# A change to a kernel

A Trainium2 kernel in Tile for eight cores. Each change is traced through the code before it is run; then its result is given, and at the end why.

## The reference

~~~python
import numpy as np
import jax
import jax.numpy as jnp
def _softmax(x, axis=-1):
    return jax.nn.softmax(x, axis=axis)
def _gelu(x):
    return jax.nn.gelu(x, approximate=True)
def _silu(x):
    return jax.nn.silu(x)
def _sigmoid(x):
    return jax.nn.sigmoid(x)
def _layernorm(x, axis=-1, eps=1e-05):
    m = jnp.mean(x, axis=axis, keepdims=True)
    v = jnp.var(x, axis=axis, keepdims=True)
    return (x - m) / jnp.sqrt(v + eps)
def _scatter_add(tgt, idx, src, axis=0):
    return tgt.at[idx].add(src)
def _segment_sum(src, seg, n):
    return jax.ops.segment_sum(src, seg, n)
kernel_name = 'mk_adaln_ffn_d1_seqx_r4_ec64cc'
def setup_float32(seed: int=0):
    np.random.seed(seed)
    _w = jnp.asarray
    def _rec_inputs():
        import jax
        import jax.numpy as jnp
        _rk = jax.random.key(0)
        x = -0.000125 + 0.9999 * jax.random.normal(jax.random.fold_in(_rk, 1), (64, 64, 1024), jnp.float32)
        _lenS = 64 - jax.random.randint(jax.random.fold_in(_rk, 7), (64,), 0, max(1, 64 // 4) + 1, jnp.int32)
        _lenS2 = 64 - jax.random.randint(jax.random.fold_in(_rk, 8), (64,), 0, max(1, 64 // 4) + 1, jnp.int32)
        cond_128 = 0.0061147 + 1.02565 * jax.random.normal(jax.random.fold_in(_rk, 11), (64, 128), jnp.float32)
        fside_S_0 = -0.022604 + 0.987366 * jax.random.normal(jax.random.fold_in(_rk, 12), (64,), jnp.float32)
        return (x, cond_128, fside_S_0)
    x, cond_128, fside_S_0 = _rec_inputs()
    def _L0_cond_setup():
        import jax, jax.numpy as jnp
        import numpy as np
        from jax import lax
        N, C_IN, L = (32, 64, 1024)
        C_OUT, K, GROUPS = (64, 9, 4)
        C_DIM, PAD, STRIDE = (128, 4, 1)
        key = jax.random.key(0)
        k1, k2, k3, k4, k5 = jax.random.split(key, 5)
        x = jax.random.normal(k1, (N, C_IN, L), dtype=jnp.float32)
        c = jax.random.normal(k2, (N, C_DIM), dtype=jnp.float32)
        weight = jax.random.normal(k3, (C_OUT, C_IN // GROUPS, K), dtype=jnp.float32)
        c_weight = jax.random.normal(k4, (C_OUT, C_DIM), dtype=jnp.float32)
        bias = jax.random.normal(k5, (C_OUT,), dtype=jnp.float32)
        return {'x': x, 'c': c, 'weight': weight, 'c_weight': c_weight, 'bias': bias}
    _L0_cond_all = _L0_cond_setup()
    _L0_cond_in = {k: v for k, v in _L0_cond_all.items() if k in ('weight', 'c_weight')}
    del _L0_cond_all
    def _L0_ffn_setup():
        import jax, jax.numpy as jnp
        import numpy as np
        B, S, D = (4, 512, 1024)
        NUM_EXPERTS, TOP_K = (3, 2)
        def _expert_outputs(h, w1, b1, w2, b2):
            pre = jnp.einsum('bsd,edf->ebsf', h, w1) + b1[:, None, None, :]
            act = jnp.stack([jnp.tanh(pre[0]), jax.nn.gelu(pre[1], approximate=False), jax.nn.silu(pre[2])])
            return jnp.einsum('ebsf,efd->ebsd', act, w2) + b2[:, None, None, :]
        key = jax.random.key(0)
        ks = jax.random.split(key, 8)
        scale_in = 1.0 / np.sqrt(D)
        scale_gate = 1.0 / np.sqrt(D + 1)
        return {'h': jax.random.normal(ks[0], (B, S, D), dtype=jnp.float32), 'gate_w': jax.random.uniform(ks[1], (D + 1, NUM_EXPERTS), minval=-scale_gate, maxval=scale_gate, dtype=jnp.float32), 'gate_b': jnp.zeros((NUM_EXPERTS,), dtype=jnp.float32), 'w1': jax.random.uniform(ks[2], (NUM_EXPERTS, D, D), minval=-scale_in, maxval=scale_in, dtype=jnp.float32), 'b1': jnp.zeros((NUM_EXPERTS, D), dtype=jnp.float32), 'w2': jax.random.uniform(ks[3], (NUM_EXPERTS, D, D), minval=-scale_in, maxval=scale_in, dtype=jnp.float32), 'b2': jnp.zeros((NUM_EXPERTS, D), dtype=jnp.float32)}
    _L0_ffn_all = _L0_ffn_setup()
    _L0_ffn_in = {k: v for k, v in _L0_ffn_all.items() if k in ('gate_w', 'gate_b', 'w1', 'b1', 'w2', 'b2')}
    del _L0_ffn_all
    return {'x': x, 'cond_128': cond_128, 'fside_S_0': fside_S_0, 'L0_cond_weight': _L0_cond_in['weight'], 'L0_cond_c_weight': _L0_cond_in['c_weight'], 'L0_ffn_gate_w': _L0_ffn_in['gate_w'], 'L0_ffn_gate_b': _L0_ffn_in['gate_b'], 'L0_ffn_w1': _L0_ffn_in['w1'], 'L0_ffn_b1': _L0_ffn_in['b1'], 'L0_ffn_w2': _L0_ffn_in['w2'], 'L0_ffn_b2': _L0_ffn_in['b2']}
def reference_float32(x, cond_128, fside_S_0, L0_cond_weight, L0_cond_c_weight, L0_ffn_gate_w, L0_ffn_gate_b, L0_ffn_w1, L0_ffn_b1, L0_ffn_w2, L0_ffn_b2):
    import jax
    import jax.numpy as jnp
    def _L0_cond_ref(x, c, weight, c_weight, bias):
        import jax, jax.numpy as jnp
        import numpy as np
        from jax import lax
        N, C_IN, L = (32, 64, 1024)
        C_OUT, K, GROUPS = (64, 9, 4)
        C_DIM, PAD, STRIDE = (128, 4, 1)
        out = lax.conv_general_dilated(x, weight, window_strides=(STRIDE,), padding=[(PAD, PAD)], dimension_numbers=('NCH', 'OIH', 'NCH'), feature_group_count=GROUPS)
        ctx = jnp.einsum('nd,od->no', c, c_weight)
        out = out + ctx[:, :, None] + bias[None, :, None]
        return out
    def _L0_ffn_ref(h, gate_w, gate_b, w1, b1, w2, b2):
        import jax, jax.numpy as jnp
        import numpy as np
        B, S, D = (4, 512, 1024)
        NUM_EXPERTS, TOP_K = (3, 2)
        def _expert_outputs(h, w1, b1, w2, b2):
            pre = jnp.einsum('bsd,edf->ebsf', h, w1) + b1[:, None, None, :]
            act = jnp.stack([jnp.tanh(pre[0]), jax.nn.gelu(pre[1], approximate=False), jax.nn.silu(pre[2])])
            return jnp.einsum('ebsf,efd->ebsd', act, w2) + b2[:, None, None, :]
        b, s, d = h.shape
        vision_len = int(s * 0.3)
        text_strength = jnp.mean(jnp.abs(h[:, vision_len:, :]), axis=(1, 2), keepdims=True)
        vision_strength = jnp.mean(jnp.abs(h[:, :vision_len, :]), axis=(1, 2), keepdims=True)
        modality_ratio = text_strength / (vision_strength + 1e-08)
        modality_ratio = jnp.broadcast_to(modality_ratio, (b, s, 1))
        router_input = jnp.concatenate([h, modality_ratio], axis=-1)
        gate_logits = router_input @ gate_w + gate_b
        gate_scores = jax.nn.softmax(gate_logits, axis=-1)
        top_val, top_idx = jax.lax.top_k(gate_scores, TOP_K)
        top_val = top_val / (jnp.sum(top_val, axis=-1, keepdims=True) + 1e-08)
        expert_out = _expert_outputs(h, w1, b1, w2, b2)
        moe_out = jnp.zeros_like(h)
        batch_idx = jnp.arange(b)
        for i in range(TOP_K):
            j = top_idx[:, 0, i]
            out_i = expert_out[j, batch_idx]
            moe_out = moe_out + top_val[..., i:i + 1] * out_i
        return moe_out
    x = x + _L0_ffn_ref(_L0_cond_ref(x, cond_128, L0_cond_weight, L0_cond_c_weight, fside_S_0), L0_ffn_gate_w, L0_ffn_gate_b, L0_ffn_w1, L0_ffn_b1, L0_ffn_w2, L0_ffn_b2)
    return x
_drawn_inputs = setup_float32
def setup_float32(seed=0):
    import zlib
    import numpy as np
    out = dict(_drawn_inputs(seed))
    spreads = {'L0_ffn_gate_b': (0.0, 0.504), 'L0_ffn_b1': (0.0, 0.798), 'L0_ffn_b2': (0.0, 0.1)}
    factors = {}
    for name, (base, spread) in spreads.items():
        noise = np.random.default_rng([zlib.crc32(name.encode()), seed]).standard_normal(out[name].shape)
        drawn = base * np.exp(spread * noise) if base else spread * noise
        out[name] = jnp.asarray(drawn.astype(out[name].dtype))
    for name, factor in factors.items():
        out[name] = (out[name] * factor).astype(out[name].dtype)
    return out
def setup_inputs():
    return {k: jnp.asarray(v).astype(jnp.bfloat16) for k, v in setup_float32(0).items()}
def reference(**inputs):
    out = reference_float32(**{k: v.astype(jnp.float32) for k, v in inputs.items()})
    return jax.tree.map(lambda v: v.astype(jnp.bfloat16), out)
~~~

## The kernel

This version passes the check below.

~~~python
import ml_dtypes
import numpy as np
from concourse import mybir, bass
from concourse.libnrt import TRN2_NUM_CORES_PER_NODE as NODE, PhysicalAddress, get_dma_mask_from_physical, logical_to_physical_core_id
from concourse.kernels.custom_comms.operand import DstId, remote_transfer
from concourse.kernels.custom_comms.mesh import tile_mesh_allgather_device
I32 = mybir.dt.int32
ET = mybir.EngineType
BF = mybir.dt.bfloat16
F32 = mybir.dt.float32
ALU = mybir.AluOpType
ACT = mybir.ActivationFunctionType
AX = mybir.AxisListType
def input_shard_spec():
    ax = ("core_a", "core_b", "hbm")
    return {"x": (ax, None, None), "cond_128": (ax, None)}
def consts():
    c = np.zeros((128, 192), np.float32)
    c[:, 0:128] = np.eye(128)
    k = c[:, 128:]
    k[:, 0:8] = np.arange(8)
    k[:8, 8:16] = np.triu(np.ones((8, 8)), 1)
    k[:, 16:24] = 1
    k[:, 24:33] = [0, 0, 0, 2, 2, 2, 1, 1, 1]
    k[:8, 33] = np.arange(8)
    k[:, 34] = np.arange(128) % 64
    k[:, 35:38] = np.arange(3)
    k[:, 38:46] = [2, 2, 4, 4, 6, 6, 8, 8]
    k[:, 46:50] = [1, 3, 5, 7]
    k[:, 56] = np.arange(128) // 16 % 2 == 0
    k[:, 57] = np.arange(128) // 16 % 2 == 1
    q = np.arange(128) % 32
    k[:, 58] = (q >= 4) & (q < 8)
    k[:, 59] = (q < 4) * 1.0 - k[:, 58]
    k[:, 60:64] = (q < 8)[:, None] & (q[:, None] % 4 == np.arange(4))
    return c.astype(ml_dtypes.bfloat16)
def cores(arm):
    lg = arm.logical % NODE
    ph = lambda q: logical_to_physical_core_id(q, arm.node_id_4, trn_type="TRN2")
    return lg % 8, ph(lg), lambda r: ph(lg - lg % 8 + r)
def kernel(tc, ins, outs):
    nc = tc.nc
    x, cond, cbias = ins["x"], ins["cond_128"], ins["fside_S_0"]
    cw, ccw = ins["L0_cond_weight"], ins["L0_cond_c_weight"]
    gw, gb = ins["L0_ffn_gate_w"], ins["L0_ffn_gate_b"]
    w1, b1, w2, b2 = ins["L0_ffn_w1"], ins["L0_ffn_b1"], ins["L0_ffn_w2"], ins["L0_ffn_b2"]
    out = outs[0]
    const_d = nc.inline_tensor(consts(), name="const_c")
    V = nc.vector
    OK = "the indices are computed in range"
    def load_regs(ap, eng, hi):
        return nc.values_load_multi_w_load_instructions(ap, engines=[eng], min_val=0, max_val=hi, skip_runtime_bounds_check_because=OK)[1]
    man = tc.manual_schedule()
    man.__enter__()
    with tc.sbuf_pool(name="cst", bufs=1) as cst, tc.sbuf_pool(name="wk", bufs=2) as wk:
        w1p_cm = tc.sbuf_pool(name="w1p", bufs=1)
        w1p = w1p_cm.__enter__()
        wn = cst.tile([64, 16, 9], BF, name="wn")
        nc.sync.dma_start(out=wn[:], in_=cw[:, :, :])
        cb = cst.tile([128, 192], BF, name="cb")
        nc.sync.dma_start(out=cb[:], in_=const_d[:])
        ident = cb[:, 0:128]
        xp = cst.tile([128, 4, 1040], BF, name="xp", tag="xp")
        warm = cst.tile([128, 512], BF, name="warm")
        V.memset(warm[:], 0.0)
        ones = cst.tile([128, 1], F32, name="ones")
        V.memset(ones[:], 1.0)
        V.memset(xp[:, :, 0:4], 0.0)
        V.memset(xp[:, :, 1028:1040], 0.0)
        hush = cst.tile([128, 2], F32, name="hush")
        nc.scalar.activation(hush[:, 0:1], ones[:], ACT.Exp)
        for p in range(4):
            nc.sync.dma_start(out=xp[:, p, 4:1028], in_=x[2 * p:2 * p + 2].rearrange("n c l -> (n c) l"))
        ccn = cst.tile([64, 128], BF, name="ccn")
        nc.gpsimd.dma_start(out=ccn[:], in_=ccw[:, :])
        cn = cst.tile([8, 128], BF, name="cn")
        nc.gpsimd.dma_start(out=cn[:], in_=cond[:, :])
        biasb = cst.tile([1, 64], BF, name="biasb")
        nc.gpsimd.dma_start(out=biasb[:], in_=cbias[:].unsqueeze(0))
        gwm = cst.tile([128, 8, 3], BF, name="gwm")
        nc.gpsimd.dma_start(out=gwm[:], in_=gw[0:1024, :].rearrange("(m s) e -> m s e", s=8))
        gwl = cst.tile([128, 3], BF, name="gwl")
        nc.gpsimd.dma_start(out=gwl[:], in_=gw[1024:1025, :].to_broadcast([128, 3]))
        gbb = cst.tile([128, 3], BF, name="gbb")
        nc.gpsimd.dma_start(out=gbb[:], in_=gb[:].unsqueeze(0).to_broadcast([128, 3]))
        W1 = []
        for hf in range(2):
            W1.append(w1p.tile([128, 3, 8, 512], BF, name=f"w1_{hf}"))
            for e in range(3):
                nc.sync.dma_start(out=W1[hf][:, e], in_=w1[e, :, 512 * hf:512 * hf + 512].rearrange("(m s) f -> m s f", s=8))
            if hf == 0:
                b1b = cst.tile([128, 3, 1024], BF, name="b1b")
                nc.sync.dma_start(out=b1b[:], in_=b1[:, :].unsqueeze(0).to_broadcast([128, 3, 1024]))
        hT = cst.tile([128, 8, 8, 64], BF, name="hT", tag="hT")
        h0lo = cst.tile([128, 8, 8], BF, name="h0lo")
        h0f = cst.tile([128, 8, 8], F32, name="h0f")
        A = cst.tile([128, 8, 2], F32, name="A")
        ctx = cst.tile([128, 64], BF, name="ctx")
        ones1 = cst.tile([1, 128], BF, name="ones1")
        cTr = cst.tile([128, 4, 32], BF, name="cTr")
        sel = cst.tile([128, 4, 128], BF, name="sel", tag="at00")
        wr = cst.tile([128, 9, 64], BF, name="wr")
        hs = cst.tile([128, 8, 8, 64], BF, name="hs")
        info = cst.tile([8, 1], F32, name="info")
        infb = cst.tile([8, 18], BF, name="infb")
        ir = cst.tile([1, 3, 8], I32, name="ir")
        ip = cst.tile([1, 4, 2], I32, name="ip")
        ohx = cst.tile([8, 8, 64], BF, name="ohx")
        with tc.psum_pool(name="pa", bufs=1) as pa:
            T = [pa.tile([128, 2, 512], F32, name=f"T{i}") for i in range(4)]
            wa, wb = T[2], T[3]
            def heat(n):
                for _ in range(n):
                    nc.tensor.matmul(T[1][:, 1, :], warm[:, 0:128], warm[:], start=True, stop=True)
            wm = cst.tile([64, 9, 2, 16], BF, name="wm")
            ck = cst.tile([128, 64], F32, name="ck")
            V.tensor_copy(ck[:], cb[:, 128:192])
            for c in range(2):
                V.tensor_scalar(out=wm[:, :, c, :], in0=wn[:].rearrange("o i k -> o k i"), scalar1=ck[0:64, 56 + c:57 + c], scalar2=None, op0=ALU.mult)
            heat(8)
            V.memset(cTr[:], 0.0)
            V.memset(ones1[:], 1.0)
            B = cst.tile([8, 3], F32, name="B")
            M = cst.tile([8, 3], F32, name="M")
            H = cst.tile([8, 2, 4], F32, name="H")
            Lo = cst.tile([8, 3], F32, name="Lo")
            V.memset(B[:], 0.0)
            V.memset(M[:, 0:1], 6.0)
            V.memset(M[:, 2:3], 7.0)
            V.memset(H[:], 0.0)
            od = cst.tile([8, 2, 3, 8], F32, name="od")
            V.memset(od[:], 0.0)
            V.memset(Lo[:], 0.0)
            V.tensor_copy(infb[:, 17:18], ck[0:8, 33:34])
            V.tensor_copy(sel[:], cb[:, 188:192].unsqueeze(2).to_broadcast([128, 4, 128]))
            nc.tensor.matmul(wb[:, 1, 0:64], ccn[:], ident[0:64, 0:64], start=True, stop=True)
            nc.tensor.matmul(wb[:, 1, 64:72], cn[:], ident[0:8, 0:8], start=True, stop=True)
            for k in range(9):
                for r in range(4):
                    ps = T[2 + k // 5][32 * r:32 * r + 32, 0, 64 * (k % 5):64 * (k % 5) + 64]
                    nc.tensor.matmul(ps, wm[:, 8 - k].rearrange("o c i -> o (c i)"), ident[0:64, 0:64], start=True, stop=True, skip_group_check=True, tile_position=(0, 32 * r))
            heat(4)
            V.tensor_copy(wr[:, 0:5, :], wa[:, 0, 0:320].rearrange("p (k c) -> p k c", c=64))
            nc.scalar.copy(wr[:, 5:9, :], wb[:, 0, 0:256].rearrange("p (k c) -> p k c", c=64))
            cwT = cst.tile([128, 64], BF, name="cwT")
            chi = cst.tile([128, 64], BF, name="chi")
            clo = cst.tile([128, 64], F32, name="clo")
            nc.scalar.copy(cwT[:], wb[:, 1, 0:64])
            for h in range(2):
                nc.scalar.copy(cTr[:, h:4:2, 0:8].rearrange("m i (g p) -> m i g p", g=2), wb[:, 1, 64:72].rearrange("m (p i) -> m i p", i=2).unsqueeze(2).to_broadcast([128, 2, 2, 4]))
            def context():
                cx = wa[:, 1, 0:64]
                nc.tensor.matmul(cx, cTr[:].rearrange("m r j -> m (r j)"), cwT[:], start=True, stop=False)
                nc.tensor.matmul(cx, ones1[:], biasb[:], start=False, stop=True)
                V.tensor_copy(chi[:], cx)
                V.tensor_scalar(out=clo[:], in0=cx, scalar1=ck[:, 58:59], scalar2=None, op0=ALU.mult)
                V.scalar_tensor_tensor(out=ctx[:], in0=chi[:], scalar=ck[:, 59:60], in1=clo[:], op0=ALU.mult, op1=ALU.add)
            for p in range(4):
                ps = T[2 * (p % 2):2 * (p % 2) + 2]
                for u in range(16):
                    if (p, u) == (0, 3):
                        context()
                    s0, s1 = max(0, u - 8), min(7, u)
                    for r in range(4):
                        nc.tensor.matmul(
                            ps[r // 2][:, r % 2, s0 * 32:(s1 + 1) * 32],
                            xp[32 * r:32 * r + 32, p, u:u + 1017:8],
                            wr[32 * r:32 * r + 32, 8 - u + s0:8 - u + s1 + 1, 32 * (r % 2):32 * (r % 2) + 32],
                            start=(u == 0), stop=False, skip_group_check=True)
                for r in range(4):
                    nc.tensor.matmul(ps[r // 2][:, r % 2, 0:256], sel[32 * r:32 * r + 32, p, :], ctx[32 * r:32 * r + 32, 32 * (r % 2):32 * (r % 2) + 32].unsqueeze(1).to_broadcast([32, 8, 32]), start=False, stop=True, skip_group_check=True)
                for n2 in range(2):
                    dst = hT[:, :, 2 * p + n2, :].rearrange("p s (h c) -> p h s c", h=2)
                    pv = ps[n2][:, :, 0:256].rearrange("p h (s c) -> p h s c", c=32)
                    if n2:
                        nc.scalar.copy(dst, pv)
                        nc.scalar.copy(h0f[:, 2 * p + 1, :], ps[1][:, 0, 0:256:32])
                        nc.scalar.copy(h0f[:, 2 * p, :], ps[0][:, 0, 0:256:32])
                    else:
                        V.tensor_copy(dst, pv)
                n = 2 * p
                junk = wk.tile([128, 8, 64], BF, name="junk", tag="t", bufs=3)
                for j, cs in enumerate((slice(0, 19), slice(19, 64))):
                    nc.scalar.activation(junk[:, :, cs], hT[:, :, n, cs], ACT.Abs, accum_out=A[:, n, j:j + 1])
                    V.tensor_reduce(out=A[:, n + 1, j:j + 1], in_=hT[:, :, n + 1, cs], op=ALU.add, axis=AX.XY, apply_absolute_value=True)
                nc.gpsimd.tensor_tensor(out=h0lo[:, n:n + 2, :], in0=h0f[:, n:n + 2, :], in1=hT[:, :, n:n + 2, 0].rearrange("p s n -> p n s"), op=ALU.subtract)
            g0, gs, RC, rows = T[0][0:8, 0, 256:259], T[0][0:8, 1, 256:258], T[1][0:8, 0, 256:262].rearrange("b (k e) -> b k e", k=2), T[1][0:1, 1, 256:280].rearrange("a (k b) -> a k b", k=3)
            for s in range(8):
                nc.tensor.matmul(g0, hT[:, s, :, 0], gwm[:, s, :], start=(s == 0), stop=False, skip_group_check=True)
            for s in range(8):
                nc.tensor.matmul(g0, h0lo[:, :, s], gwm[:, s, :], start=False, stop=(s == 7), skip_group_check=True)
            for j in range(2):
                nc.tensor.matmul(gs[:, j:j + 1], A[:, :, j], ones[:], start=True, stop=True)
            def heat2(n):
                for _ in range(n):
                    nc.tensor.matmul(T[0][:, 1, 0:256], warm[:, 0:128], warm[:, 0:256], start=True, stop=True)
            heat2(6)
            iota, tri, one8 = ck[0:8, 0:8], cb[0:8, 136:144], cb[0:8, 144:152]
            L = cst.tile([8, 3], F32, name="L")
            d = cst.tile([8, 8], F32, name="d")
            V.tensor_tensor(out=L[:], in0=g0, in1=gbb[0:8, :], op=ALU.add)
            V.tensor_scalar(out=d[:, 0:1], in0=gs[:, 0:1], scalar1=1.0 / (19 * 1024), scalar2=1e-8, op0=ALU.mult, op1=ALU.add)
            V.tensor_scalar(out=d[:, 1:2], in0=gs[:, 1:2], scalar1=1.0 / (45 * 1024), scalar2=None, op0=ALU.mult)
            V.tensor_scalar(out=L[:], in0=L[:], scalar1=d[:, 0:1], scalar2=None, op0=ALU.mult)
            V.reciprocal(d[:, 2:3], d[:, 0:1])
            V.scalar_tensor_tensor(out=L[:], in0=gwl[0:8, :], scalar=d[:, 1:2], in1=L[:], op0=ALU.mult, op1=ALU.add)
            V.tensor_tensor(out=info[:, 0:1], in0=d[:, 1:2], in1=d[:, 2:3], op=ALU.mult)
            Q = cst.tile([8, 3, 2], F32, name="Q")
            L0 = L[:, 0:1].to_broadcast([8, 2])
            V.tensor_tensor(out=Q[:, 0, :], in0=L0, in1=L[:, 1:3], op=ALU.is_ge)
            V.tensor_tensor(out=Q[:, 1:3, 0], in0=L0, in1=L[:, 1:3], op=ALU.is_lt)
            V.tensor_tensor(out=Q[:, 1, 1:2], in0=L[:, 1:2], in1=L[:, 2:3], op=ALU.is_ge)
            V.tensor_tensor(out=Q[:, 2, 1:2], in0=L[:, 1:2], in1=L[:, 2:3], op=ALU.is_lt)
            W = cst.tile([8, 3], F32, name="W")
            V.tensor_tensor(out=W[:], in0=Q[:, :, 0], in1=Q[:, :, 1], op=ALU.add)
            V.tensor_tensor(out=infb[:, 1:10].rearrange("b (k e) -> b k e", k=3), in0=W[:].unsqueeze(1).to_broadcast([8, 3, 3]),
                            in1=ck[0:8, 24:33].rearrange("b (k e) -> b k e", k=3), op=ALU.is_equal)
            X = infb[:, 1:4]
            nc.tensor.matmul(RC[:, 1, :], one8, X, start=True, stop=True)
            nc.tensor.matmul(RC[:, 0, :], tri, X, start=True, stop=True)
            heat2(10)
            V.tensor_copy(Lo[:, 1:2], X[:, 0:1])
            V.tensor_scalar(out=Lo[:, 0:1], in0=X[:, 0:1], scalar1=-1.0, scalar2=1.0, op0=ALU.mult, op1=ALU.add)
            lf = cst.tile([8, 3], F32, name="lf")
            lx = cst.tile([8, 3], F32, name="lx")
            t0 = cst.tile([8, 3], F32, name="t0")
            t1 = cst.tile([8, 3], F32, name="t1")
            V.tensor_tensor(out=od[:, 0], in0=RC[:, 1, :].unsqueeze(2).to_broadcast([8, 3, 8]), in1=ck[0:8, 38:46].unsqueeze(1).to_broadcast([8, 3, 8]), op=ALU.is_ge)
            V.tensor_tensor(out=od[:, 1, :, 0:4], in0=RC[:, 1, :].unsqueeze(2).to_broadcast([8, 3, 4]), in1=ck[0:8, 46:50].unsqueeze(1).to_broadcast([8, 3, 4]), op=ALU.is_equal)
            V.tensor_reduce(out=H[:, :, 1:4], in_=od[:], op=ALU.add, axis=AX.X)
            V.tensor_tensor(out=lf[:], in0=RC[:, 0, :], in1=H[:, 0, 1:4], op=ALU.is_equal)
            V.tensor_tensor(out=B[:, 1:3], in0=H[:, 0, 0:2], in1=H[:, 0, 1:3], op=ALU.add)
            V.tensor_scalar(out=M[:, 1:2], in0=H[:, 1, 1:2], scalar1=6.0, scalar2=None, op0=ALU.add)
            V.tensor_tensor(out=lx[:], in0=X, in1=lf[:], op=ALU.mult)
            V.tensor_tensor(out=t0[:], in0=RC[:, 0, :], in1=B[:], op=ALU.add)
            V.tensor_tensor(out=lf[:], in0=lf[:], in1=M[:], op=ALU.mult)
            V.scalar_tensor_tensor(out=t1[:], in0=H[:, 1, 1:4], scalar=1.0, in1=Lo[:], op0=ALU.subtract, op1=ALU.add)
            V.tensor_reduce(out=d[:, 3:4], in_=lx[:], op=ALU.add, axis=AX.X)
            V.tensor_tensor(out=t0[:], in0=t0[:], in1=lf[:], op=ALU.max)
            V.tensor_scalar(out=t1[:], in0=t1[:], scalar1=-1.0, scalar2=None, op0=ALU.mult)
            V.tensor_tensor(out=t0[:], in0=t0[:], in1=X, op=ALU.mult)
            S = infb[:, 10:16].rearrange("b (k e) -> b k e", k=2)
            V.scalar_tensor_tensor(out=S[:, 0, :], in0=t1[:], scalar=d[:, 3:4], in1=Lo[:], op0=ALU.mult, op1=ALU.add)
            V.tensor_reduce(out=d[:, 4:5], in_=t0[:], op=ALU.add, axis=AX.X)
            V.tensor_tensor(out=t1[:], in0=X, in1=S[:, 0, :], op=ALU.add)
            oh = cst.tile([8, 2, 8], BF, name="oh")
            V.tensor_scalar(out=oh[:, 0, :], in0=iota, scalar1=d[:, 4:5], scalar2=None, op0=ALU.is_equal)
            V.tensor_scalar(out=oh[:, 1, :], in0=iota, scalar1=d[:, 4:5], scalar2=2.0, op0=ALU.is_equal, op1=ALU.mult)
            V.tensor_scalar(out=S[:, 1, :], in0=t1[:], scalar1=-1.0, scalar2=1.0, op0=ALU.mult, op1=ALU.add)
            nc.tensor.matmul(rows[:, 0, :], infb[:, 17:18], oh[:, 0, :], start=True, stop=True)
            for k in range(2):
                for e in range(1, 3):
                    nc.tensor.matmul(rows[:, 1 + k, :], S[:, k, e:e + 1], oh[:, e - 1, :], start=(e == 1), stop=(e == 2))
            heat2(6)
            V.tensor_copy(ip[:], rows[:, 1:3, 0:8:2].rearrange("a k p -> a p k"))
            V.tensor_copy(ir[:], rows)
            rn = load_regs(ir[0:1, 0, :], ET.DVE, 7)
            for q in range(8):
                V.tensor_copy(hs[:, :, q, :], hT[:, :, bass.ds(rn[q], 1), :].rearrange("m s n c -> m s (n c)"))
            pk = ip[:].rearrange("a p k -> a (p k)")
            re = load_regs(pk[:, 0:2], ET.PE, 2) + load_regs(pk[:, 2:8], ET.PE, 2)
            rd = load_regs(pk, ET.DVE, 2)
            rs = load_regs(ir[0:1, 0, :], ET.SP, 7)
            sa, sb = load_regs(ir[0:1, 2, 6:8], ET.SP, 2)
            V.tensor_copy(infb[:, 0:1], info[:])
            V.tensor_tensor(out=infb[:, 16:17], in0=info[:, 0:1], in1=infb[:, 0:1], op=ALU.subtract)
            V.tensor_copy(ohx[:], oh[:, 0, :].unsqueeze(2).to_broadcast([8, 8, 64]))
        lhs = lambda p, s: hs[:, s, 2 * p:2 * p + 2, :].rearrange("m n c -> m (n c)")
        one = lambda ap: ap.rearrange("m a f -> m (a f)")
        b1m = cst.tile([128, 1024], BF, name="b1m")
        for h, r in ((0, sa), (1, sb)):
            nc.sync.dma_start(out=b1m[64 * h:64 * h + 64, :], in_=b1[bass.ds(r, 1), :].to_broadcast([64, 1024]))
        w1x = []
        def load_w1x(hf):
            w1x.append(w1p.tile([128, 8, 512], BF, name=f"w1x{hf}", tag="w1x"))
            nc.sync.dma_start(out=w1x[hf][:], in_=w1[bass.ds(sb, 1), :, 512 * hf:512 * hf + 512].rearrange("a (m s) f -> m (a s) f", s=8))
        load_w1x(0)
        W2 = []
        def load_w2(dh):
            W2.append(cst.tile([128, 3, 8, 512], BF, name=f"w2_{dh}"))
            for e in range(3):
                nc.sync.dma_start(out=W2[dh][:, e], in_=w2[e, :, 512 * dh:512 * dh + 512].rearrange("(j p) d -> p j d", p=128))
        load_w2(0)
        load_w2(1)
        xr, w2x = [], []
        b2b = cst.tile([128, 3, 1024], BF, name="b2b")
        def load_rest():
            nc.sync.dma_start(out=b2b[:], in_=b2[:, :].unsqueeze(0).to_broadcast([128, 3, 1024]))
            for p in range(4):
                xr.append(wk.tile([128, 1024], BF, name="xr", bufs=4))
                for h in range(2):
                    nc.sync.dma_start(out=xr[p][64 * h:64 * h + 64, :], in_=x[bass.ds(rs[2 * p + h], 1)].rearrange("n c l -> (n c) l"))
            for dh, (tag, w) in enumerate((("hT", 512), ("xp", 520))):
                w2x.append(cst.tile([128, 8, w], BF, name=f"w2x{dh}", tag=tag))
                nc.sync.dma_start(out=w2x[dh][:, :, 0:512], in_=w2[bass.ds(sb, 1), :, 512 * dh:512 * dh + 512].rearrange("a (j p) d -> p (a j) d", p=128))
        K = cst.tile([128, 4, 3], F32, name="K")
        C = cst.tile([128, 4, 2, 3], F32, name="C")
        C2 = cst.tile([128, 4, 2], F32, name="C2")
        ti = cst.tile([128, 4, 18], F32, name="ti")
        rowf = cst.tile([128, 4], F32, name="rowf")
        def gates_mm(pz):
            gt = pz.tile([128, 4, 32], F32, name="gt", bufs=1)
            for p in range(4):
                oc = ohx[:, 2 * p:2 * p + 2, :].rearrange("b i c -> b (i c)")
                nc.tensor.matmul(gt[:, p, 0:18], oc, infb[:], start=True, stop=True)
                for s in range(8):
                    nc.tensor.matmul(gt[:, p, 20:23], lhs(p, s), gwm[:, s, :], start=(s == 0), stop=(s == 7))
            return gt
        lg = cst.tile([128, 4, 3], F32, name="lg")
        t3 = cst.tile([128, 4, 3], F32, name="t3")
        mx = cst.tile([128, 4, 1], F32, name="mx")
        E = cst.tile([128, 4, 3], F32, name="E")
        bc3 = lambda a: a.to_broadcast([128, 4, 3])
        def gates_1(gt):
            V.tensor_copy(ti[:], gt[:, :, 0:18])
            V.tensor_tensor(out=lg[:], in0=gt[:, :, 20:23], in1=gbb[:].unsqueeze(1).to_broadcast([128, 4, 3]), op=ALU.add)
            V.scalar_tensor_tensor(out=rowf[:], in0=gt[:, :, 17], scalar=64.0, in1=ck[:, 34:35].to_broadcast([128, 4]), op0=ALU.mult, op1=ALU.add)
            V.tensor_tensor(out=ti[:, :, 0:1], in0=ti[:, :, 0:1], in1=ti[:, :, 16:17], op=ALU.add)
            V.tensor_tensor(out=t3[:], in0=gwl[:].unsqueeze(1).to_broadcast([128, 4, 3]), in1=bc3(ti[:, :, 0:1]), op=ALU.mult)
            V.tensor_tensor(out=lg[:], in0=lg[:], in1=t3[:], op=ALU.add)
            V.tensor_reduce(out=mx[:], in_=lg[:], op=ALU.max, axis=AX.X)
            V.tensor_tensor(out=lg[:], in0=lg[:], in1=bc3(mx[:]), op=ALU.subtract)
            nc.scalar.activation(E[:], lg[:], ACT.Exp)
            nc.scalar.activation(hush[:, 1:2], ones[:], ACT.Tanh)
        def gates_2():
            sc = cst.tile([128, 4, 8], F32, name="sc")
            c = lambda i: sc[:, :, i:i + 1]
            e = lambda i: E[:, :, i:i + 1]
            V.tensor_tensor(out=c(1), in0=e(0), in1=e(1), op=ALU.max)
            V.tensor_tensor(out=c(0), in0=e(0), in1=e(1), op=ALU.min)
            V.tensor_reduce(out=c(3), in_=E[:], op=ALU.add, axis=AX.X)
            V.tensor_tensor(out=c(2), in0=c(1), in1=e(2), op=ALU.min)
            V.tensor_tensor(out=c(4), in0=c(1), in1=e(2), op=ALU.max)
            V.reciprocal(c(3), c(3))
            V.tensor_tensor(out=c(5), in0=c(0), in1=c(2), op=ALU.max)
            V.tensor_tensor(out=sc[:, :, 4:6], in0=sc[:, :, 4:6], in1=c(3).to_broadcast([128, 4, 2]), op=ALU.mult)
            V.scalar_tensor_tensor(out=c(6), in0=c(4), scalar=1e-8, in1=c(5), op0=ALU.add, op1=ALU.add)
            V.reciprocal(c(6), c(6))
            V.tensor_tensor(out=sc[:, :, 4:6], in0=sc[:, :, 4:6], in1=c(6).to_broadcast([128, 4, 2]), op=ALU.mult)
            V.tensor_tensor(out=K[:], in0=ti[:, :, 4:7], in1=bc3(c(4)), op=ALU.mult)
            V.tensor_tensor(out=t3[:], in0=ti[:, :, 7:10], in1=bc3(c(5)), op=ALU.mult)
            V.tensor_tensor(out=K[:], in0=K[:], in1=t3[:], op=ALU.add)
            V.tensor_tensor(out=C[:], in0=ti[:, :, 10:16].rearrange("t p (k e) -> t p k e", k=2), in1=K[:].unsqueeze(2).to_broadcast([128, 4, 2, 3]), op=ALU.mult)
            V.tensor_scalar(out=C2[:], in0=C[:, :, :, 2], scalar1=0.5, scalar2=None, op0=ALU.mult)
        every = cst.tile([128, 8, 4], F32, name="every")
        rowi = cst.tile([128, 8, 4], I32, name="rowi")
        rowj = cst.tile([128, 2, 8], I32, name="rowj")
        rowl = cst.tile([128, 3, 4], I32, name="rowl")
        def share_rows():
            tile_mesh_allgather_device(tc, every[:], rowf[:], "R p f -> S p R f", replica_groups=[list(range(8))])
        def row_index():
            for r in range(8):
                V.tensor_scalar(out=rowi[:, r, :], in0=every[:, r, :], scalar1=512.0 * r, scalar2=None, op0=ALU.add)
            V.tensor_copy(rowl[:], rowi[:, 5:8, :])
            for dh in range(2):
                V.tensor_scalar(out=rowj[:, dh], in0=rowi[:, :, 3], scalar1=2.0, scalar2=float(dh), op0=ALU.mult, op1=ALU.add)
        actT = {(p, k): cst.tile([128, 8, 128], BF, name=f"at{p}{k}", tag=f"at{p}{k}") for p in range(4) for k in range(2)}
        units = [(hf, p, k) for hf in range(2) for p in range(4) for k in range(2)]
        zt, at = {}, {}
        pz_cm = tc.psum_pool(name="pz", bufs=2)
        pz = pz_cm.__enter__()
        def l1_mm(u):
            hf, p, k = u
            z = zt[u] = pz.tile([128, 512], F32, name="z", bufs=3)
            for s in range(8):
                st = dict(start=(s == 0), stop=(s == 7))
                if (p, k) == (3, 1):
                    st["skip_group_check"] = True
                    nc.tensor.matmul(z[0:64, :], hs[:, s, 6, :], one(W1[hf][:, bass.ds(re[7], 1), s, :]), **st)
                    nc.tensor.matmul(z[64:128, :], hs[:, s, 7, :], w1x[hf][:, s, :], **st)
                else:
                    nc.tensor.matmul(z[:], lhs(p, s), one(W1[hf][:, bass.ds(re[2 * p + k], 1), s, :]), **st)
        zbs = {}
        def l1_bias(u):
            hf, p, k = u
            f = slice(512 * hf, 512 * hf + 512)
            zb = zbs[u] = wk.tile([128, 512], F32, name="zb", tag="zb", bufs=4)
            bias = b1m[:, f] if (p, k) == (3, 1) else one(b1b[:, bass.ds(rd[2 * p + k], 1), f])
            V.tensor_tensor(out=zb[:], in0=zt[u][:], in1=bias, op=ALU.add)
        def l1_act(u):
            hf, p, k = u
            zb = zbs[u]
            use = {0: (0, 1), 1: (1, 2)}[k] if p < 3 else (0, 1, 2)
            a = None
            for n, e in enumerate(use):
                t = wk.tile([128, 512], BF, name="t", tag="t", bufs=3)
                c = C[:, p, k, e:e + 1]
                last = n == len(use) - 1
                o = lambda: wk.tile([128, 512], BF, name="af", bufs=LAG + 2) if last else wk.tile([128, 512], BF, name="a", bufs=2)
                if e == 2:
                    c2 = C2[:, p, k:k + 1]
                    nc.scalar.activation(t[:], zb[:], ACT.Tanh, scale=0.5)
                    V.tensor_scalar(out=t[:], in0=t[:], scalar1=c2, scalar2=c2, op0=ALU.mult, op1=ALU.add)
                    V.tensor_tensor(out=t[:], in0=t[:], in1=zb[:], op=ALU.mult)
                    b = o()
                    V.tensor_tensor(out=b[:], in0=t[:], in1=a[:], op=ALU.add)
                else:
                    nc.scalar.activation(t[:], zb[:], ACT.Tanh if e == 0 else ACT.Gelu)
                    b = o()
                    if n:
                        V.scalar_tensor_tensor(out=b[:], in0=t[:], scalar=c, in1=a[:], op0=ALU.mult, op1=ALU.add)
                    else:
                        V.tensor_scalar(out=b[:], in0=t[:], scalar1=c, scalar2=None, op0=ALU.mult)
                a = b
            at[u] = a
        def l1_tr(u):
            hf, p, k = u
            tp = pz.tile([128, 4, 128], BF, name="tp")
            for j in range(4):
                nc.tensor.transpose(tp[:, j, :], at[u][:, 128 * j:128 * j + 128], ident[:])
            nc.scalar.copy(actT[p, k][:, 4 * hf:4 * hf + 4, :], tp[:])
        xbs = {}
        def xbias(p, exs=(0, 1, 2)):
            if 0 in exs:
                xbs[p] = wk.tile([128, 1024], F32, name="xb")
            xb = xbs[p]
            for ex in exs:
                V.scalar_tensor_tensor(out=xb[:], in0=b2b[:, ex], scalar=K[:, p, ex:ex + 1], in1=xr[p][:] if ex == 0 else xb[:], op0=ALU.mult, op1=ALU.add)
        LAG = 4
        for i, u in enumerate(units):
            l1_mm(u)
            if i == 0:
                gt = gates_mm(pz)
                l1_bias(u)
                gates_1(gt)
                share_rows()
            elif i == 1:
                l1_bias(u)
                gates_2()
                l1_act(units[0])
            else:
                l1_bias(u)
                l1_act(units[i - 1])
                if i >= 13:
                    xbias(0, (i - 13,))
            if i == 7:
                load_w1x(1)
                load_rest()
            if i >= LAG:
                l1_tr(units[i - LAG])
        l1_act(units[-1])
        row_index()
        w1p_cm.__exit__(None, None, None)
        man.__exit__(None, None, None)
        man = tc.manual_schedule(engines={ET.PE, ET.DVE, ET.Activation, ET.Pool})
        man.__enter__()
        rows = out[:, :, :].rearrange("n c l -> (n c) l")
        halves = rows.rearrange("b (h l) -> (b h) l", h=2)
        with tc.sbuf_pool(name="rvp", bufs=1) as rvp:
            rv = [[rvp.tile([128, 1024], BF, name=f"rv{p}_{r}") for r in range(1, 8)] for p in range(4)]
            with tc.collective(replica_groups=[list(range(8))], shared_outs=[t[:] for l in rv for t in l], sems=5) as cc:
                def send(p, dh, ob):
                    sl = slice(512 * dh, 512 * dh + 512)
                    sem = cc.sems[p if p < 3 else 3 + dh]
                    for arm in tc.SwitchCoreId([ET.Pool, ET.SP] if p == 3 or dh else [ET.Pool], n=4 * NODE):
                        r, ps, of = cores(arm)
                        if r:
                            pa = PhysicalAddress.from_phys(of(0))
                            cc.remote_dma_fused([remote_transfer(dst_ids=[DstId(rid=pa.rid, pnc=pa.pnc)], dma_engine_mask=get_dma_mask_from_physical(ps, of(0)),
                                                                 remote_sem=sem.sem, src=ob[:, sl], dst=rv[p][r - 1][:, sl])])
                            continue
                        total = sum(bin(get_dma_mask_from_physical(of(q), ps)).count("1") for q in range(1, 8))
                        if (p, dh) == (0, 0):
                            cc.wait_entry_barrier(synchronizes=[ob[:, sl]])
                        if p < 3 and not dh:
                            continue
                        w = sl if p == 3 else slice(0, 1024)
                        view, index = (halves, lambda q: rowj[:, dh, q:q + 1]) if p == 3 else (rows, lambda q: rowi[:, q, p:p + 1])
                        scatter(view, index(0), ob[:, w])
                        cc.wait_inc(sem, total if p == 3 else 2 * total, acquire=[t[:, w] for t in rv[p]])
                        for q in range(1, 5):
                            scatter(view, index(q), rv[p][q - 1][:, w])
                        for q in range(5, 8):
                            for h in range(2):
                                mark(nc.sync.dma_start(out=rows[bass.ds(rr[h][(q - 5) * 4 + p], 64), w], in_=rv[p][q - 1][64 * h:64 * h + 64, w]))
                def scatter(view, index, data):
                    mark(nc.gpsimd.indirect_dma_start(view, bass.IndirectOffsetOnAxis(ap=index, axis=0), data, None))
                def mark(w):
                    tc.add_to_no_dep_group("rows", w.ins)
                    tc.declare_no_dep(w.ins, group="rows", reason="each rank, position and half writes rows of its own")
                rr = [load_regs(rowl[64 * h:64 * h + 1, :, :].rearrange("a q p -> a (q p)"), ET.SP, 4096 - 64) for h in range(2)]
                late = list(units[-LAG:])
                for p in range(4):
                    xb = xbs[p]
                    ob = wk.tile([128, 1024], BF, name="ob")
                    for dh in range(2):
                        sl = slice(512 * dh, 512 * dh + 512)
                        o = pz.tile([128, 512], F32, name="o")
                        for j in range(8):
                            nc.tensor.matmul(o[:], actT[p, 0][:, j, :], one(W2[dh][:, bass.ds(re[2 * p], 1), j, :]), start=(j == 0), stop=False, skip_group_check=True)
                        for j in range(8):
                            st = dict(start=False, stop=(j == 7), skip_group_check=True)
                            if p < 3:
                                nc.tensor.matmul(o[:], actT[p, 1][:, j, :], one(W2[dh][:, bass.ds(re[2 * p + 1], 1), j, :]), **st)
                            else:
                                nc.tensor.matmul(o[0:64, :], actT[p, 1][:, j, 0:64], one(W2[dh][:, bass.ds(re[7], 1), j, :]), **st)
                                nc.tensor.matmul(o[64:128, :], actT[p, 1][:, j, 64:128], w2x[dh][:, j, 0:512], **st)
                        if late:
                            l1_tr(late.pop(0))
                        V.tensor_tensor(out=ob[:, sl], in0=o[:], in1=xb[:, sl], op=ALU.add)
                        send(p, dh, ob)
                    if p < 3:
                        xbias(p + 1)
        pz_cm.__exit__(None, None, None)
    man.__exit__(None, None, None)
~~~

## The check

Each version is built for the chip and then run in the instruction-level simulator with its race detector on. The run must end, and the outputs must be finite and agree with the reference within bounds. A version can fail by a data race, a semaphore race, a deadlock, NaN or inf, wrong values, a read of memory that it has not written, or a refusal by the build. The simulator fills memory that was never written with NaN and refuses most reads of bytes that still belong to an earlier tile. Tile gives a tile its slot at its first write; tiles of one tag take their slots in the order in which the code first writes them, while other ready work may be reordered; a deadlock over slots is found when the kernel is built.

## Change 1, to the kernel above

~~~diff
--- before.py
+++ after.py
@@ -24,7 +24,7 @@
     k[:, 24:33] = [0, 0, 0, 2, 2, 2, 1, 1, 1]
     k[:8, 33] = np.arange(8)
     k[:, 34] = np.arange(128) % 64
-    k[:, 35:38] = np.arange(3)
+    k[:3, 50:53] = np.eye(3)
     k[:, 38:46] = [2, 2, 4, 4, 6, 6, 8, 8]
     k[:, 46:50] = [1, 3, 5, 7]
     k[:, 56] = np.arange(128) // 16 % 2 == 0
@@ -194,7 +194,9 @@
             def heat2(n):
                 for _ in range(n):
                     nc.tensor.matmul(T[0][:, 1, 0:256], warm[:, 0:128], warm[:, 0:256], start=True, stop=True)
-            heat2(6)
+            logT = T[2][0:3, 0, :]
+            for s in range(8):
+                nc.tensor.matmul(logT, gwm[:, s, :], hT[:, s, :, :].rearrange("m n c -> m (n c)"), start=(s == 0), stop=(s == 7), skip_group_check=True)
             iota, tri, one8 = ck[0:8, 0:8], cb[0:8, 136:144], cb[0:8, 144:152]
             L = cst.tile([8, 3], F32, name="L")
             d = cst.tile([8, 8], F32, name="d")
@@ -218,7 +220,7 @@
             X = infb[:, 1:4]
             nc.tensor.matmul(RC[:, 1, :], one8, X, start=True, stop=True)
             nc.tensor.matmul(RC[:, 0, :], tri, X, start=True, stop=True)
-            heat2(10)
+            heat2(17)
             V.tensor_copy(Lo[:, 1:2], X[:, 0:1])
             V.tensor_scalar(out=Lo[:, 0:1], in0=X[:, 0:1], scalar1=-1.0, scalar2=1.0, op0=ALU.mult, op1=ALU.add)
             lf = cst.tile([8, 3], F32, name="lf")
@@ -251,14 +253,19 @@
             for k in range(2):
                 for e in range(1, 3):
                     nc.tensor.matmul(rows[:, 1 + k, :], S[:, k, e:e + 1], oh[:, e - 1, :], start=(e == 1), stop=(e == 2))
-            heat2(6)
+            heat2(10)
             V.tensor_copy(ip[:], rows[:, 1:3, 0:8:2].rearrange("a k p -> a p k"))
             V.tensor_copy(ir[:], rows)
-            rn = load_regs(ir[0:1, 0, :], ET.DVE, 7)
+            rn = []
             for q in range(8):
+                if q in (0, 2):
+                    rn += load_regs(ir[0:1, 0, q:(8 if q else 2)], ET.DVE, 7)
                 V.tensor_copy(hs[:, :, q, :], hT[:, :, bass.ds(rn[q], 1), :].rearrange("m s n c -> m s (n c)"))
+            lgs = wk.tile([3, 8, 64], F32, name="lgs", tag="zb", bufs=4)
+            for q in range(8):
+                V.tensor_copy(lgs[:, q, :].unsqueeze(1), logT.rearrange("e (n c) -> e n c", n=8)[:, bass.ds(rn[q], 1), :])
             pk = ip[:].rearrange("a p k -> a (p k)")
-            re = load_regs(pk[:, 0:2], ET.PE, 2) + load_regs(pk[:, 2:8], ET.PE, 2)
+            re = load_regs(pk[:, 0:2], ET.PE, 2)
             rd = load_regs(pk, ET.DVE, 2)
             rs = load_regs(ir[0:1, 0, :], ET.SP, 7)
             sa, sb = load_regs(ir[0:1, 2, 6:8], ET.SP, 2)
@@ -303,8 +310,7 @@
             for p in range(4):
                 oc = ohx[:, 2 * p:2 * p + 2, :].rearrange("b i c -> b (i c)")
                 nc.tensor.matmul(gt[:, p, 0:18], oc, infb[:], start=True, stop=True)
-                for s in range(8):
-                    nc.tensor.matmul(gt[:, p, 20:23], lhs(p, s), gwm[:, s, :], start=(s == 0), stop=(s == 7))
+                nc.tensor.matmul(gt[:, p, 20:23], lgs[:, 2 * p:2 * p + 2, :].rearrange("e i c -> e (i c)"), ck[0:3, 50:53], start=True, stop=True)
             return gt
         lg = cst.tile([128, 4, 3], F32, name="lg")
         t3 = cst.tile([128, 4, 3], F32, name="t3")
@@ -419,6 +425,8 @@
         LAG = 4
         for i, u in enumerate(units):
             l1_mm(u)
+            if i == 1:
+                re += load_regs(pk[:, 2:8], ET.PE, 2)
             if i == 0:
                 gt = gates_mm(pz)
                 l1_bias(u)
~~~

### Trace

1. The hunks, in order.
   - `consts`: `k[:, 35:38] = np.arange(3)` goes; `k[:3, 50:53] = np.eye(3)` comes. Columns of `cb` and `ck`.
   - After the `gs` matmuls: `heat2(6)` goes; eight matmuls fill `logT = T[2][0:3, 0, :]`, first bank of `T[2]`, partitions 0 to 2, reading `gwm` and `hT`.
   - `heat2(10)` becomes `heat2(17)`: `T[0]` second bank, columns 0:256.
   - `heat2(6)` after `rows` becomes `heat2(10)`; the DVE load of `rn` is split in two; `lgs` [3, 8, 64] F32 under tag `zb` is filled by eight copies from `logT`; `re` now loads two registers only.
   - `gates_mm`: eight bf16 matmuls per `p` become one F32 matmul of `lgs` with `ck[0:3, 50:53]`.
   - Unit loop: at `i == 1`, `re += load_regs(pk[:, 2:8], ET.PE, 2)`.

2. Constants. Does anything still read columns 35:38, or already use 50:53? The readers of `ck` take 0:8, 24:33, 33, 34, 38:46, 46:50, 56, 57, 58 and 59; those of `cb` past 128 take 136:144 (k 8:16), 144:152 (16:24) and 188:192 (60:64). No reader of 35:38 remains and 50:53 was free. `V.tensor_copy(ck[:], cb[:, 128:192])` carries the identity to F32, and `ck` lives in `cst` through `gates_1`. Its bytes are written before the first use.

3. The `logT` shapes. `hT` is [128, 8, 8, 64], so `hT[:, s, :, :]` flattens "m n c" to a contiguous [128, 512]. `gwm[:, s, :]` is [128, 3] stationary, so the output is [3, 512] F32: 2048 bytes, exactly one bank. For s=0 `start` holds, for s=4 neither flag, for s=7 `stop`. All 512 columns on partitions 0 to 2 are written. Both inputs are bf16 and the target is PSUM, which is legal.

4. Is the first bank of `T[2]` free by then? Conv steps p=1 and p=3 have `ps = T[2:4]`, so `ps[0]` is `T[2]`. At p=3 it is read by `V.tensor_copy(dst, pv)` for n2=0 and by `nc.scalar.copy(h0f[:, 2 * p, :], ps[0][:, 0, 0:256:32])`. Each overlaps partitions 0 to 2 and columns 0:256 of `logT`, so Tile orders the first new matmul behind both. The matmuls also read `hT` images 6 and 7, written by those evacuations. The Trainium skill, on the PSUM page, warns about two TensorE writes from different row tiles into one bank; here the conv's row-tiled writes must end before the evacuation, and `logT` starts after the evacuation, so the two do not overlap.

5. Does `start=True` at s=0 damage another group? It clears bits of that bank in quadrant 0 only. `g0` is in `T[0]` bank 0, `gs` in `T[0]` bank 1, `RC` in `T[1]` bank 0, `rows` in `T[1]` bank 1. None shares the bank. The conv group of p=3 is complete. Nothing to follow here.

6. The larger heats. `heat2` writes `T[0]` bank 1, columns 0:256, whereas `gs` holds 256:258 of that bank. Could the DVE read of `gs` meet a heat? The 17 heats are after the `RC` matmuls on PE, and those need `X`, which DVE writes after `d[:, 0:1]` and `d[:, 1:2]` have been read from `gs`. The removed early heats were the ones that sat beside those reads. `heat2(10)` follows the `rows` matmuls and touches nothing still to be read. Removing the first six takes no needed value away, as `warm` products are never read.

7. The split `rn`. q=0: slice 0:2 gives two values. q=1: no load. q=2: slice 2:8 adds six, length 8, before `rn[2]` is used. q=7 uses `rn[7]`. `ir` is written once, by `V.tensor_copy(ir[:], rows)`, before both loads, and never overwritten. The number of DVE registers is unchanged.

8. The `lgs` copies. Source `logT.rearrange("e (n c) -> e n c", n=8)[:, bass.ds(rn[q], 1), :]` is [3, 1, 64]; destination `lgs[:, q, :].unsqueeze(1)` is [3, 1, 64]. DVE may read PSUM, F32 at an element-aligned offset of 256 bytes times the index; the index is at most 7, ending at 512 columns, inside the bank. Output is SBUF. One PSUM input, so the limit of one PSUM tensor input holds. Do later PSUM tiles overwrite `logT` first? The copies are inside the `with tc.psum_pool(name="pa")` block, and a `pz` tile taking those banks has to wait for the release, which depends on all accessors.

9. Tag `zb`, `bufs=4`. `lgs` needs 8·64·4 = 2048 bytes per partition; `zb` needs 512·4 = 2048. No growth. Order of first writes: `lgs` slot 0, `zb` of units 0, 1, 2 in slots 1, 2, 3, and unit 3 back in slot 0. Can unit 3 block for ever? Slot 0 frees once the four `gates_mm` matmuls of i=0 finish; these need only `lgs`, `ck`, `ohx`, `infb`, all written by DVE before `l1_bias(units[0])`. PE has passed them long before unit 3. Afterwards unit i reuses the slot of unit i-4, whose `l1_act` was issued at i-3. For unit 15 the same holds. No cycle arises.

10. The gate matmul. `lgs[:, 2p:2p+2, :]` flattens to [3, 128] F32 stationary; moving is [3, 3] F32; output `gt[:, p, 20:23]` is [128, 3]. Are F32 operands on TensorE usable here? The matmul `gs[:, j:j + 1]` from `A` and `ones` is the same kind, and both sides are F32. Both operands start at partition 0. Its `start` clears bits for the `gt` bank, but the group at 0:18 is already finished and only overwritten data exist; no partial sum is open.

11. Is the value the same? Before: sum over s of `hs[:, s, q]` transposed times `gwm[:, s]`, where `hs[:, :, q]` is `hT` at `rn[q]`. Now `lgs[e, q, c]` is the same sum at `rn[q]`, and the identity turns it to row i·64+c, column e. p=0 gives q=0,1; p=3 gives q=6,7. The row order matches `lhs(p, s)`. Routing still comes from `g0` in `L`, untouched, so F32 rounding could only nudge gate weights.

12. The late `re`. i=0 uses `re[0]`; i=1 runs `l1_mm` first, with `re[2*0+1]` = `re[1]`, then the list grows to 8; i=2 uses `re[2]`; units with (3, 1) use `re[7]` from i=7 on. The closure sees the grown list, as `re` is a local of `kernel`. `ip` is a single `cst` tile written once, so the late load reads the same integers. The load sits after `share_rows`, outside any core switch, and precedes all later uses on PE.

13. `hT` is reused by `w2x[0]` under tag `hT`. Its readers now include the eight `logT` matmuls; they precede the `lgs` copies and the write comes from `load_rest` at i=7, and the release includes them.

14. Weighing. No fault was found in ordering, shapes, slots or values. The riskiest new access is the DVE read of `logT` at a register offset just before `pa` closes; release of `T[2]` on all accessors closes it. Second is slot sharing of `lgs` with `zb`, closed by `gates_mm` running at i=0, three units before slot 0 is wanted again. The forecast is a pass.

Verdict before the run: it passes the check (chance of passing: 90 in 100).

### Result

The version passed the check.

## Why change 1 passed

A near version gave wrong values:

~~~text
AssertionError: relative error 4.528085e-01 > 2e-2
assert 0.45280850652907517 < 0.02
~~~

From that version to this one:

~~~diff
--- before.py
+++ after.py
@@ -25,5 +25,5 @@
     k[:8, 33] = np.arange(8)
     k[:, 34] = np.arange(128) % 64
-    k[:3, 40:43] = np.eye(3)
+    k[:3, 50:53] = np.eye(3)
     k[:, 38:46] = [2, 2, 4, 4, 6, 6, 8, 8]
     k[:, 46:50] = [1, 3, 5, 7]
@@ -311,5 +311,5 @@
                 oc = ohx[:, 2 * p:2 * p + 2, :].rearrange("b i c -> b (i c)")
                 nc.tensor.matmul(gt[:, p, 0:18], oc, infb[:], start=True, stop=True)
-                nc.tensor.matmul(gt[:, p, 20:23], lgs[:, 2 * p:2 * p + 2, :].rearrange("e i c -> e (i c)"), ck[0:3, 40:43], start=True, stop=True)
+                nc.tensor.matmul(gt[:, p, 20:23], lgs[:, 2 * p:2 * p + 2, :].rearrange("e i c -> e (i c)"), ck[0:3, 50:53], start=True, stop=True)
             return gt
         lg = cst.tile([128, 4, 3], F32, name="lg")
~~~

The change adds a constant, and that is where it could most easily have broken. `gates_mm` multiplies `lgs` by three columns of `ck`, which must hold the identity. In `consts` the lines run top to bottom and the last assignment to a column wins. After `k[:3, 50:53] = np.eye(3)` come slices 38:46, 46:50, 56, 57, 58, 59 and 60:64. None reaches 50, 51 or 52, and rows 3 and up of those columns, left zero, are not read by `ck[0:3, 50:53]`.

The near version wrote `k[:3, 40:43] = np.eye(3)` just above `k[:, 38:46] = [2, 2, 4, 4, 6, 6, 8, 8]`, so the identity was lost and columns 40, 41, 42 held 4, 4, 6 in every row. Each token's `gt[:, p, 20:23]` then became 4, 4 and 6 times the sum of its three logits, so the softmax and both gate weights were wrong although finite. That fits its `relative error 4.528085e-01 > 2e-2`. Routing comes from `g0` and the thresholds in 38:46 survived, so only the weights suffered. The deciding rule comes from the code: the order of assignments.

The trace in hindsight. The forecast was right. One detail is false, without effect on the forecast: step 4 says that `hT` images 6 and 7 are written by the two evacuations of `T[2]` it names, but only `V.tensor_copy(dst, pv)` writes image 6; the `h0f` copy writes no `hT`, and image 7 comes from `nc.scalar.copy(dst, pv)` out of `T[3]`, a dependence that Tile tracks as well. Step 2 decided the constant, but thinly: it listed the readers of `ck` and `cb` and called 50:53 free, without going through the assignments below the new line in `consts`. Those later writes, not the readers, broke the near version. Step 14 also ranked the `logT` read and the `zb` slots as the riskiest places, above the constant. The result settles, for this check, the doubts of steps 4, 8, 9 and 12: the bank of `T[2]`, the register-offset read before `pa` closes, `lgs` sharing four slots with `zb`, and the late growth of `re`. The chip itself was not run.

To carry over. When a change adds a block to a packed constant table, compare its columns with every assignment that follows it as well as with the readers, since a later overlapping slice replaces it silently and gives finite wrong values.
